# Tail softplus sums moved from the Vector queue to the GpSimd queue, and the Tensor queue's start of the first recurrent step reordered with per-chunk waits

A Trainium2 kernel in raw Bass, reviewed for correctness before it was run.

## The reference

~~~python
import numpy as np
import jax
import jax.numpy as jnp
def _softmax(x, axis=-1):
    return jax.nn.softmax(x, axis=axis)
def _gelu(x):
    return jax.nn.gelu(x, approximate=True)
def _silu(x):
    return jax.nn.silu(x)
def _sigmoid(x):
    return jax.nn.sigmoid(x)
def _layernorm(x, axis=-1, eps=1e-05):
    m = jnp.mean(x, axis=axis, keepdims=True)
    v = jnp.var(x, axis=axis, keepdims=True)
    return (x - m) / jnp.sqrt(v + eps)
def _scatter_add(tgt, idx, src, axis=0):
    return tgt.at[idx].add(src)
def _segment_sum(src, seg, n):
    return jax.ops.segment_sum(src, seg, n)
kernel_name = 'mk_cond_resid_d2_seqx_r2_b08f0a'
def setup_inputs(seed: int=0):
    np.random.seed(seed)
    _w = jnp.asarray
    def _rec_inputs():
        import jax
        import jax.numpy as jnp
        _rk = jax.random.key(seed)
        x = -0.0003929 + 0.9999 * jax.random.normal(jax.random.fold_in(_rk, 1), (128, 128, 512), jnp.float32)
        _lenS = 128 - jax.random.randint(jax.random.fold_in(_rk, 7), (128,), 0, max(1, 128 // 4) + 1, jnp.int32)
        _lenS2 = 128 - jax.random.randint(jax.random.fold_in(_rk, 8), (128,), 0, max(1, 128 // 4) + 1, jnp.int32)
        cond_1024 = 0.00061147 + 0.102565 * jax.random.normal(jax.random.fold_in(_rk, 11), (128, 512), jnp.float32)
        return (x, cond_1024)
    x, cond_1024 = _rec_inputs()
    def _L0_cond_setup():
        import jax, jax.numpy as jnp
        import numpy as np
        key = jax.random.key(seed)
        ks = jax.random.split(key, 8)
        B, L, D, N, K = (4, 2048, 512, 64, 4)
        return {'x': jax.random.normal(ks[0], (B, L, D), dtype=jnp.float32), 'conv_w': jax.random.normal(ks[1], (K, 1, D), dtype=jnp.float32) * 0.1, 'conv_b': jnp.zeros((D,), dtype=jnp.float32), 'Wp': jax.random.normal(ks[2], (D, 2 * N), dtype=jnp.float32) * (1.0 / np.sqrt(D)), 'bp': jnp.zeros((2 * N,), dtype=jnp.float32), 'Ws': jax.random.normal(ks[3], (D, N), dtype=jnp.float32) * (1.0 / np.sqrt(D)), 'bs': jnp.zeros((N,), dtype=jnp.float32), 'A_log': jax.random.normal(ks[4], (N,), dtype=jnp.float32) * 0.02, 'dt_log': jax.random.normal(ks[5], (N,), dtype=jnp.float32) * 0.02, 'Wo': jax.random.normal(ks[6], (N, D), dtype=jnp.float32) * (1.0 / np.sqrt(N)), 'bo': jnp.zeros((D,), dtype=jnp.float32)}
    _L0_cond_all = _L0_cond_setup()
    _L0_cond_in = {k: v for k, v in _L0_cond_all.items() if k in ('conv_b', 'Wp', 'bp', 'Ws', 'bs', 'A_log', 'dt_log', 'Wo', 'bo')}
    del _L0_cond_all
    def _L1_cond_setup():
        import jax, jax.numpy as jnp
        import numpy as np
        N, T, D, H = (128, 256, 512, 512)
        key = jax.random.key(seed)
        k1, k2, k3, k4 = jax.random.split(key, 4)
        x = jax.random.normal(k1, (N, T, D), dtype=jnp.float32)
        h0 = jax.random.normal(k2, (N, H), dtype=jnp.float32)
        Wx = jax.random.normal(k3, (D, H), dtype=jnp.float32) / np.sqrt(D)
        Wh = jax.random.normal(k4, (H, H), dtype=jnp.float32) / np.sqrt(H)
        b = jnp.zeros((H,), dtype=jnp.float32)
        return {'x': x, 'h0': h0, 'Wx': Wx, 'Wh': Wh, 'b': b}
    _L1_cond_all = _L1_cond_setup()
    _L1_cond_in = {k: v for k, v in _L1_cond_all.items() if k in ('Wx', 'Wh', 'b')}
    del _L1_cond_all
    return {'x': x, 'cond_1024': cond_1024, 'L0_cond_conv_b': _L0_cond_in['conv_b'], 'L0_cond_Wp': _L0_cond_in['Wp'], 'L0_cond_bp': _L0_cond_in['bp'], 'L0_cond_Ws': _L0_cond_in['Ws'], 'L0_cond_bs': _L0_cond_in['bs'], 'L0_cond_A_log': _L0_cond_in['A_log'], 'L0_cond_dt_log': _L0_cond_in['dt_log'], 'L0_cond_Wo': _L0_cond_in['Wo'], 'L0_cond_bo': _L0_cond_in['bo'], 'L1_cond_Wx': _L1_cond_in['Wx'], 'L1_cond_Wh': _L1_cond_in['Wh'], 'L1_cond_b': _L1_cond_in['b']}
def reference(x, cond_1024, L0_cond_conv_b, L0_cond_Wp, L0_cond_bp, L0_cond_Ws, L0_cond_bs, L0_cond_A_log, L0_cond_dt_log, L0_cond_Wo, L0_cond_bo, L1_cond_Wx, L1_cond_Wh, L1_cond_b):
    import jax
    import jax.numpy as jnp
    def _L0_cond_ref(x, conv_w, conv_b, Wp, bp, Ws, bs, A_log, dt_log, Wo, bo):
        import jax, jax.numpy as jnp
        import numpy as np
        B, L, D = x.shape
        K = conv_w.shape[0]
        N = Ws.shape[1]
        x_pad = jnp.pad(x, ((0, 0), (K - 1, 0), (0, 0)))
        conv = conv_b + sum((x_pad[:, k:k + L, :] * conv_w[k, 0] for k in range(K)))
        proj = conv @ Wp + bp
        B_t = jax.nn.softplus(proj[..., :N])
        C_t = jnp.tanh(proj[..., N:])
        u = x @ Ws + bs
        A = -jax.nn.softplus(A_log)
        dt = jax.nn.softplus(dt_log)
        decay = 1.0 + dt * A
        def step(state, inputs):
            u_t, b_t, c_t = inputs
            state = decay * state + dt * b_t * u_t
            return (state, c_t * state)
        init = jnp.zeros((B, N), dtype=x.dtype)
        xs = tuple((jnp.swapaxes(a, 0, 1) for a in (u, B_t, C_t)))
        _, ys = jax.lax.scan(step, init, xs, unroll=4)
        y = jnp.swapaxes(ys, 0, 1)
        return y @ Wo + bo
    def _L1_cond_ref(x, h0, Wx, Wh, b):
        import jax, jax.numpy as jnp
        import numpy as np
        N, T, D, H = (128, 256, 512, 512)
        xW = jnp.einsum('ntd,dh->tnh', x, Wx) + b
        def step(h, xw_t):
            h_next = jnp.tanh(h @ Wh + xw_t)
            return (h_next, h_next)
        _, hs = jax.lax.scan(step, h0, xW)
        return jnp.swapaxes(hs, 0, 1)
    x = x + _L0_cond_ref(x, cond_1024[:, None, :], L0_cond_conv_b, L0_cond_Wp, L0_cond_bp, L0_cond_Ws, L0_cond_bs, L0_cond_A_log, L0_cond_dt_log, L0_cond_Wo, L0_cond_bo)
    x = x + _L1_cond_ref(x, cond_1024, L1_cond_Wx, L1_cond_Wh, L1_cond_b)
    return x
_drawn_inputs = setup_inputs
def setup_inputs(seed=0):
    import zlib
    import numpy as np
    out = dict(_drawn_inputs(seed))
    spreads = {'L0_cond_conv_b': (0.0, 0.1),
     'L0_cond_bp': (0.0, 0.1),
     'L0_cond_bs': (0.0, 0.1),
     'L0_cond_bo': (0.0, 0.1),
     'L1_cond_b': (0.0, 0.1)}
    factors = {'L0_cond_A_log': 8.0, 'L0_cond_dt_log': 8.0}
    for name, (base, spread) in spreads.items():
        noise = np.random.default_rng([zlib.crc32(name.encode()), seed]).standard_normal(out[name].shape)
        drawn = base * np.exp(spread * noise) if base else spread * noise
        out[name] = jnp.asarray(drawn.astype(out[name].dtype))
    for name, factor in factors.items():
        out[name] = (out[name] * factor).astype(out[name].dtype)
    return out
~~~

## The kernel before

This version passed the check below.

~~~python
from contextlib import ExitStack
import concourse.bass as bass
from concourse import mybir
F32 = mybir.dt.float32
F32R = mybir.dt.float32r
U32 = mybir.dt.uint32
ALU = mybir.AluOpType
ACT = mybir.ActivationFunctionType
BATCH = 128
TIME = 128
D = 512
N = 64
P = 128
KC = D // P
RING = 16
CH = 4
PER_BANK = 4
LOADS = D // CH
BANKS = P // PER_BANK
G = 4
GROUPS = TIME // G
SOFT_SLOTS = 4
VECTORS = KC + 5
PAIRS = BANKS // 2
LAG = 3
DMA = 16
def wait(engine, sem, value):
    if not isinstance(value, int) or value > 0:
        engine.wait_ge(sem, value)
def build(nc, x_rev, x_dtb, hankel, h0_t, vectors, Wp, Ws, Wo, Wx, Wh, b, out):
    ctx = ExitStack()
    with ctx:
        def sb(stack, name, shape, dt=F32):
            return stack.enter_context(nc.sbuf_tensor(name, shape, dt))
        def sem(name):
            return ctx.enter_context(nc.semaphore(name))
        bank = [ctx.enter_context(nc.psum_tensor(f"bank{i}", [P, 512], F32)) for i in range(8)]
        CONV, TURN, PROJ = bank[0:4], bank[4:6] + bank[0:2], bank[2:4] + bank[6:8]
        ZB, HB, XB, UB = bank[0:2], bank[2:4], bank[6:8] + bank[4:6], bank[5]
        bc = sb(ctx, "bc", [P, TIME * BATCH])
        ident = sb(ctx, "ident", [P, P])
        wp_now = sb(ctx, "wp_now", [P, 2 * P + 1])
        turned = sb(ctx, "turned", [P, 4, 512])
        ws_f = turned[:, 2, 0:KC * N].rearrange("p (c n) -> p c n", c=KC)
        wo_f = turned[:, 3]
        vec = sb(ctx, "vec", [P, VECTORS])
        bo_c, bp_c, bs_c, logs = vec[:, 0:KC], vec[:, KC:KC + 2], vec[0:N, KC + 2:KC + 3], vec[:, KC + 3:KC + 5]
        rates = sb(ctx, "rates", [P, 4])
        rates_e = sb(ctx, "rates_e", [P, 2])
        ws_hl = sb(ctx, "ws_hl", [P, KC, 2 * N], F32R)
        wo_hi = sb(ctx, "wo_hi", [P, D], F32R)
        wo_lo = sb(ctx, "wo_lo", [P, D], F32R)
        with ExitStack() as first:
            t_ring = sb(first, "t_ring", [P, RING, CH, TIME])
            x_ring = sb(first, "x_ring", [P, RING, CH, BATCH])
            conv = sb(first, "conv", [P, TIME, P])
        wx_hi = sb(ctx, "wx_hi", [P, KC, D], F32R)
        wx_lo = sb(ctx, "wx_lo", [P, KC, D], F32R)
        wh_hi = sb(ctx, "wh_hi", [P, KC, D], F32R)
        wh_lo = sb(ctx, "wh_lo", [P, KC, D], F32R)
        with ExitStack() as splitting:
            w_f = sb(splitting, "w_f", [P, KC, D])
        x_hi = sb(ctx, "x_hi", [P, KC, G, BATCH], F32R)
        hT_hi = sb(ctx, "hT_hi", [P, KC, BATCH], F32R)
        hT_lo = sb(ctx, "hT_lo", [P, KC, BATCH], F32R)
        b_rows = sb(ctx, "b_rows", [P, D])
        h0_f = sb(ctx, "h0_f", [P, KC, BATCH])
        x_f = sb(ctx, "x_f", [P, 2, KC, G, BATCH])
        x_lo = sb(ctx, "x_lo", [P, KC, G, BATCH], F32R)
        x1_f = sb(ctx, "x1_f", [P, 2, KC, G, BATCH])
        x1_hi = sb(ctx, "x1_hi", [P, KC, G, BATCH], F32R)
        x1_lo = sb(ctx, "x1_lo", [P, KC, G, BATCH], F32R)
        h_f = sb(ctx, "h_f", [P, D])
        z_f = sb(ctx, "z_f", [P, D])
        u_lo = sb(ctx, "u_lo", [N, G * BATCH])
        u_sum = sb(ctx, "u_sum", [P, G * BATCH])
        c_f = sb(ctx, "c_f", [P, G * BATCH])
        v_f = sb(ctx, "v_f", [P, G, BATCH])
        s_f = sb(ctx, "s_f", [P, G, BATCH])
        y_f = sb(ctx, "y_f", [P, G * BATCH])
        y_hl = sb(ctx, "y_hl", [P, G * BATCH], F32R)
        soft = [x_f[:, 1, i].rearrange("p t b -> p (t b)") for i in range(SOFT_SLOTS)]
        def rows_of_b(par):
            return slice(N, P) if par else slice(0, N)
        def rows_of_c(par):
            return rows_of_b(1 - par)
        def f(ap):
            return ap.bitcast(F32)
        ring_loaded = [sem(f"ring_loaded{i}") for i in range(RING)]
        conv_done = sem("conv_done")
        conv_copied_act = sem("conv_copied_act")
        conv_copied_dve = sem("conv_copied_dve")
        turn_done = sem("turn_done")
        turn_copied = sem("turn_copied")
        wp_loaded = sem("wp_loaded")
        proj_done = sem("proj_done")
        proj_added = sem("proj_added")
        ident_zero = sem("ident_zero")
        ident_ready = sem("ident_ready")
        vec_loaded = sem("vec_loaded")
        ws_wo_loaded = sem("ws_wo_loaded")
        rate_step = sem("rate_step")
        rate_act = sem("rate_act")
        wo_scaled = sem("wo_scaled")
        wx_loaded = sem("wx_loaded")
        wh_loaded = sem("wh_loaded")
        late_loaded = sem("late_loaded")
        pool_step = sem("pool_step")
        weights_ready = sem("weights_ready")
        abs_ready = sem("abs_ready")
        abs_odd_ready = sem("abs_odd_ready")
        exp_ready = sem("exp_ready")
        ln_ready = sem("ln_ready")
        b_ready = sem("b_ready")
        x_loaded = [sem(f"x_loaded{i}") for i in range(2)]
        xhi_ready = sem("xhi_ready")
        xlo_ready = sem("xlo_ready")
        u_done = sem("u_done")
        ulo_ready = sem("ulo_ready")
        usum_ready = sem("usum_ready")
        c_ready = sem("c_ready")
        v_ready = sem("v_ready")
        s_ready = sem("s_ready")
        y_ready = sem("y_ready")
        yhi_ready = sem("yhi_ready")
        ylo_ready = sem("ylo_ready")
        wo_done = sem("wo_done")
        x1_ready = sem("x1_ready")
        x1hi_ready = sem("x1hi_ready")
        x1lo_ready = sem("x1lo_ready")
        z_done = sem("z_done")
        zsum_ready = sem("zsum_ready")
        h_ready = sem("h_ready")
        ht_done = sem("ht_done")
        hthi_ready = sem("hthi_ready")
        htlo_ready = sem("htlo_ready")
        out_ready = sem("out_ready")
        stored = [sem(f"stored{i}") for i in range(2)]
        def groups(engine, body):
            body(0, 0, True, False)
            body(1, 1, True, False)
            with engine.Fori(1, GROUPS // 2 - 1) as pair:
                body(2 * pair, 0, False, False)
                body(2 * pair + 1, 1, False, False)
            body(GROUPS - 2, 0, False, False)
            body(GROUPS - 1, 1, False, True)
        toeplitz = bass.AP(hankel.tensor, 0, [[1, P], [2 * P, D], [1, TIME]])
        block = ctx.enter_context(nc.Block())
        @block.sync
        def _(sp):
            def load_wp(c):
                rows = bass.ds(c * P, P)
                sp.dma_start(wp_now[:], Wp[rows, :]).then_inc(wp_loaded, DMA)
            def load_ring(n, slot):
                sp.dma_start(t_ring[:, slot], toeplitz[:, bass.ds(n * CH, CH), :]).then_inc(ring_loaded[slot], DMA)
                sp.dma_start(x_ring[:, slot], x_rev[:, bass.ds(n * CH, CH), :]).then_inc(ring_loaded[slot], DMA)
            for n in range(RING):
                load_ring(n, n)
                if n == 0:
                    sp.dma_start(vec[:], vectors).then_inc(vec_loaded, DMA)
                    sp.dma_start(wo_f, Wo).then_inc(ws_wo_loaded, DMA)
                    sp.dma_start(ws_f, Ws.rearrange("(c p) n -> p c n", p=P)).then_inc(ws_wo_loaded, DMA)
            load_wp(0)
            per_chunk = P // CH
            with sp.Fori(0, KC - 1) as c:
                for q in range(per_chunk):
                    sp.wait_ge(conv_done, BANKS * c + CH // PER_BANK * (q + 1))
                    load_ring(per_chunk * c + q + RING, q % RING)
                    if q == per_chunk - 1:
                        sp.wait_ge(proj_done, BANKS * (c + 1))
                        load_wp(c + 1)
            for q in range(per_chunk - RING):
                sp.wait_ge(conv_done, BANKS * (KC - 1) + CH // PER_BANK * (q + 1))
                load_ring(per_chunk * (KC - 1) + q + RING, q % RING)
            sp.wait_ge(conv_done, BANKS * KC)
            sp.dma_start(w_f[:], Wx.rearrange("(c p) n -> p c n", p=P)).then_inc(wx_loaded, DMA)
            def load_x(g, slot):
                sp.dma_start(x_f[:, slot], x_dtb[:, bass.ds(g * G, G), :].rearrange("(c p) t b -> p c t b", p=P))\
                  .then_inc(x_loaded[slot], DMA)
            load_x(0, 0)
            sp.dma_start(b_rows[:], b.partition_broadcast(P)).then_inc(late_loaded, DMA)
            sp.dma_start(h0_f[:], h0_t.rearrange("(c p) b -> p c b", p=P)).then_inc(late_loaded, DMA)
            sp.wait_ge(weights_ready, 3)
            sp.dma_start(w_f[:], Wh.rearrange("(c p) n -> p c n", p=P)).then_inc(wh_loaded, DMA)
            sp.wait_ge(b_ready, BANKS)
            load_x(1, 1)
            def stores_and_loads(g, par, first, last):
                if not (last or (isinstance(g, int) and g == GROUPS - 2)):
                    sp.wait_ge(x1_ready, KC * (g + 1))
                    load_x(g + 2, par)
                sp.wait_ge(out_ready, G * (g + 1))
                sp.dma_start(out[:, bass.ds(g * G, G), :].rearrange("(c p) t b -> p c t b", p=P), x1_f[:, par])\
                  .then_inc(stored[par], DMA)
            groups(sp, stores_and_loads)
            for par in range(2):
                sp.wait_ge(stored[par], DMA * GROUPS // 2)
        @block.gpsimd
        def _(pool):
            nc.gpsimd.memset(ident[:], 0.0).then_inc(ident_zero, 1)
            pool.wait_ge(ident_zero, 1)
            nc.gpsimd.affine_select(out=ident[:], in_=ident[:], compare_op=ALU.not_equal, fill=1.0, base=0,
                                    pattern=[[-1, P]], channel_multiplier=1).then_inc(ident_ready, 1)
            pool.wait_ge(ws_wo_loaded, 2 * DMA)
            nc.gpsimd.tensor_copy(ws_hl[:, :, 0:N], ws_f).then_inc(pool_step, 1)
            pool.wait_ge(wo_scaled, 1)
            nc.gpsimd.tensor_copy(wo_hi[:], wo_f).then_inc(pool_step, 1)
            pool.wait_ge(pool_step, 2)
            nc.gpsimd.tensor_tensor(ws_hl[:, :, N:2 * N], ws_f, f(ws_hl[:, :, 0:N]), ALU.subtract)\
              .then_inc(weights_ready, 1)
            nc.gpsimd.tensor_tensor(wo_lo[:], wo_f, f(wo_hi[:]), ALU.subtract).then_inc(weights_ready, 1)
            pool.wait_ge(conv_done, BANKS * KC)
            pool.wait_ge(wx_loaded, DMA)
            nc.gpsimd.tensor_copy(wx_hi[:], w_f[:]).then_inc(pool_step, 1)
            pool.wait_ge(pool_step, 3)
            nc.gpsimd.tensor_tensor(wx_lo[:], w_f[:], f(wx_hi[:]), ALU.subtract).then_inc(weights_ready, 1)
            pool.wait_ge(wh_loaded, DMA)
            nc.gpsimd.tensor_copy(wh_hi[:], w_f[:]).then_inc(pool_step, 1)
            pool.wait_ge(pool_step, 4)
            nc.gpsimd.tensor_tensor(wh_lo[:], w_f[:], f(wh_hi[:]), ALU.subtract).then_inc(weights_ready, 1)
            pool.wait_ge(late_loaded, 2 * DMA)
            nc.gpsimd.tensor_copy(hT_hi[:], h0_f[:]).then_inc(hthi_ready, 1)
            pool.wait_ge(weights_ready, 4)
            pool.wait_ge(x_loaded[0], DMA)
            nc.gpsimd.tensor_copy(x_hi[:], x_f[:, 0]).then_inc(xhi_ready, 1)
            pool.wait_ge(hthi_ready, 1)
            nc.gpsimd.tensor_tensor(hT_lo[:], h0_f[:], f(hT_hi[:]), ALU.subtract).then_inc(htlo_ready, 1)
            pool.wait_ge(turn_done, BANKS * KC)
            def x_rest(g, par):
                pool.wait_ge(xhi_ready, g + 1)
                nc.gpsimd.tensor_tensor(x_lo[:], x_f[:, par], f(x_hi[:]), ALU.subtract).then_inc(xlo_ready, 1)
            def x1_rest(g, par, chunks=range(KC)):
                for c in chunks:
                    pool.wait_ge(x1hi_ready, KC * g + c + 1)
                    nc.gpsimd.tensor_tensor(x1_lo[:, c], x1_f[:, par, c], f(x1_hi[:, c]), ALU.subtract)\
                      .then_inc(x1lo_ready, 1)
            x_rest(0, 0)
            x1_rest(0, 0, range(KC // 2, KC))
            x_rest(1, 1)
            with pool.Fori(0, GROUPS // 2 - 1) as pair:
                for g, par in ((2 * pair + 1, 1), (2 * pair + 2, 0)):
                    x_rest(g + 1, 1 - par)
                    x1_rest(g, par)
            x1_rest(GROUPS - 1, 1)
        @block.scalar
        def _(act):
            nc.scalar.preload_act_table_set("natural_log_exp_and_others")
            act.wait_ge(rate_step, 1)
            nc.scalar.activation(rates_e[:], rates[:, 0:2], ACT.Exp).then_inc(rate_act, 1)
            act.wait_ge(rate_act, 1)
            nc.scalar.activation(rates[:, 2:4], rates_e[:], ACT.Ln, bias=1.0).then_inc(rate_act, 1)
            def copy_conv(c):
                with act.Fori(0, BANKS // 4) as i:
                    m = 4 * i
                    for k in (0, 2):
                        act.wait_ge(conv_done, BANKS * c + m + k + 1)
                        nc.scalar.copy(conv[:, :, bass.ds((m + k) * PER_BANK, PER_BANK)],
                                       CONV[k][:].rearrange("p (d l) -> p l d", d=PER_BANK)).then_inc(conv_copied_act, 1)
                act.wait_ge(wp_loaded, DMA * (c + 1))
            def copy_turned(c, m, k):
                act.wait_ge(turn_done, BANKS * c + m + k + 1)
                nc.scalar.activation(turned[:, k], TURN[k][:], ACT.Identity, bias=wp_now[:, 2 * P:2 * P + 1])\
                  .then_inc(turn_copied, 1)
            act.wait_ge(weights_ready, 2)
            with act.Fori(0, KC - 1) as c:
                copy_conv(c)
                with act.Fori(0, BANKS // 4) as i:
                    for k in range(4):
                        copy_turned(c, 4 * i, k)
            nc.scalar.preload_act_table_set("natural_log_exp_and_others")
            copy_conv(KC - 1)
            def u_copy(g):
                act.wait_ge(u_done, g + 1)
                nc.scalar.copy(u_lo[:], UB[N:P, :]).then_inc(ulo_ready, 1)
            def tanh_c(g, par):
                wait(act, y_ready, g)
                cols = bass.ds(g * (G * BATCH), G * BATCH)
                nc.scalar.activation(c_f[N:P, :], bc[rows_of_c(par), cols], ACT.Tanh).then_inc(c_ready, 1)
            def soft_abs_odd(q, slot):
                n = 2 * q + 1
                act.wait_ge(proj_added, BANKS * (KC - 1) + n + 1)
                nc.scalar.activation(slot[N:P, :], bc[N:P, bass.ds(n * 512, 512)], ACT.Abs).then_inc(abs_odd_ready, 1)
            def soft_exp(q, slot):
                act.wait_ge(abs_ready, q + 1)
                act.wait_ge(abs_odd_ready, q + 1)
                nc.scalar.activation(slot, slot, ACT.Exp, scale=-1.0).then_inc(exp_ready, 1)
            def soft_ln(q, slot):
                act.wait_ge(exp_ready, q + 1)
                nc.scalar.activation(slot, slot, ACT.Ln, bias=1.0).then_inc(ln_ready, 1)
            def pair(q, i, soft_too):
                m = 2 * q - (2 * i) % 4
                copy_turned(KC - 1, m, (2 * i) % 4)
                if soft_too:
                    soft_exp(q - 3, soft[(i - 3) % 4])
                copy_turned(KC - 1, m, (2 * i) % 4 + 1)
                if soft_too:
                    soft_ln(q - 3, soft[(i - 3) % 4])
                    soft_abs_odd(q - 2, soft[(i - 2) % 4])
            for q in range(3):
                pair(q, q, False)
            soft_abs_odd(0, soft[0])
            pair(3, 3, True)
            with act.Fori(1, PAIRS // 4) as j:
                for i in range(4):
                    pair(4 * j + i, i, True)
            for q in range(PAIRS - 3, PAIRS):
                if q == PAIRS - 1:
                    u_copy(0)
                soft_exp(q, soft[q % 4])
                soft_ln(q, soft[q % 4])
                if q < PAIRS - 1:
                    soft_abs_odd(q + 1, soft[(q + 1) % 4])
            def split_x(g, par):
                act.wait_ge(x_loaded[par], DMA * ((g - par) // 2 + 1) if isinstance(g, int) else (g - par) * (DMA // 2) + DMA)
                wait(act, u_done, g)
                nc.scalar.copy(x_hi[:], x_f[:, par]).then_inc(xhi_ready, 1)
            def y_copy(g):
                act.wait_ge(y_ready, g + 1)
                wait(act, wo_done, KC * g)
                nc.scalar.copy(y_hl[N:P, :], y_f[N:P, :]).then_inc(yhi_ready, 1)
            def x1_copy(g, par):
                for c in range(KC):
                    act.wait_ge(x1_ready, KC * g + c + 1)
                    nc.scalar.copy(x1_hi[:, c], x1_f[:, par, c]).then_inc(x1hi_ready, 1)
            tanh_c(0, 0)
            y_copy(0)
            x1_copy(0, 0)
            split_x(1, 1)
            def steps(g, par, first, last):
                for s in range(G):
                    t = g * G + s
                    act.wait_ge(zsum_ready, t + 1)
                    nc.scalar.activation(h_f[:], z_f[:], ACT.Tanh).then_inc(h_ready, 1)
                    if s == 2 and not last:
                        y_copy(g + 1)
                    act.wait_ge(ht_done, t + 1)
                    nc.scalar.copy(hT_hi[:], HB[s % 2][:].rearrange("p (c b) -> p c b", c=KC)).then_inc(hthi_ready, 1)
                    if last:
                        continue
                    if s == 0:
                        u_copy(g + 1)
                        tanh_c(g + 1, 1 - par)
                    if s == 2:
                        x1_copy(g + 1, 1 - par)
                    if s == 1 and not (isinstance(g, int) and g == GROUPS - 2):
                        split_x(g + 2, par)
            groups(act, steps)
        @block.vector
        def _(dve):
            dve.wait_ge(vec_loaded, DMA)
            nc.vector.scalar_tensor_tensor(out=rates[:, 0:2], in0=logs, scalar=-1.0, in1=logs, op0=ALU.mult, op1=ALU.min)\
              .then_inc(rate_step, 1)
            dve.wait_ge(rate_act, 2)
            nc.vector.scalar_tensor_tensor(out=rates_e[:], in0=logs, scalar=0.0, in1=rates[:, 2:4], op0=ALU.max, op1=ALU.add)\
              .then_inc(rate_step, 1)
            dve.wait_ge(rate_step, 2)
            nc.vector.tensor_tensor(rates[:, 0:1], rates_e[:, 0:1], rates_e[:, 1:2], ALU.mult).then_inc(rate_step, 1)
            dve.wait_ge(ws_wo_loaded, 2 * DMA)
            nc.vector.tensor_scalar(wo_f, wo_f, rates_e[:, 1:2], None, ALU.mult).then_inc(wo_scaled, 1)
            dve.wait_ge(rate_step, 3)
            nc.vector.tensor_scalar(rates[:, 1:2], rates[:, 0:1], -1.0, 1.0, ALU.mult, ALU.add).then_inc(rate_step, 1)
            decay = rates[N:P, 1:2]
            for par in range(2):
                nc.vector.tensor_copy(bc[:].rearrange("p (g two c) -> p two g c", two=2, c=G * BATCH)[:, par],
                                      bp_c[:, par:par + 1].to_broadcast([P, GROUPS // 2, G * BATCH]))
            def copy_conv(c):
                with dve.Fori(0, BANKS // 4) as i:
                    m = 4 * i
                    for k in (1, 3):
                        dve.wait_ge(conv_done, BANKS * c + m + k + 1)
                        nc.vector.tensor_copy(conv[:, :, bass.ds((m + k) * PER_BANK, PER_BANK)],
                                              CONV[k][:].rearrange("p (d l) -> p l d", d=PER_BANK))\
                          .then_inc(conv_copied_dve, 1)
            def add_proj(c, m, k):
                dve.wait_ge(proj_done, BANKS * c + m + k + 1)
                cols = bass.ds((m + k) * 512, 512)
                nc.vector.tensor_tensor(bc[:, cols], PROJ[k][:], bc[:, cols], ALU.add).then_inc(proj_added, 1)
            with dve.Fori(0, KC - 1) as c:
                copy_conv(c)
                with dve.Fori(0, BANKS // 4) as i:
                    for k in range(4):
                        add_proj(c, 4 * i, k)
            copy_conv(KC - 1)
            def soft_abs_even(q, slot):
                n = 2 * q
                dve.wait_ge(proj_added, BANKS * (KC - 1) + n + 1)
                nc.vector.tensor_scalar(slot[0:N, :].bitcast(U32), bc[0:N, bass.ds(n * 512, 512)].bitcast(U32),
                                        0x7fffffff, None, ALU.bitwise_and).then_inc(abs_ready, 1)
            def soft_sum(q, par, slot):
                dve.wait_ge(ln_ready, q + 1)
                rows = rows_of_b(par)
                v = bc[rows, bass.ds((2 * q + par) * 512, 512)]
                nc.vector.scalar_tensor_tensor(out=v, in0=v, scalar=0.0, in1=slot[rows, :], op0=ALU.max, op1=ALU.add)\
                  .then_inc(b_ready, 1)
            def pair(q, i, soft_too):
                for par in range(2):
                    add_proj(KC - 1, 2 * q - (2 * i) % 4, (2 * i) % 4 + par)
                    if par == 0:
                        soft_abs_even(q, soft[i])
                    if soft_too:
                        soft_sum(q - 2, par, soft[(i - 2) % 4])
            for q in range(4):
                pair(q, q, q >= 2)
            with dve.Fori(1, PAIRS // 4) as j:
                for i in range(4):
                    pair(4 * j + i, i, True)
            for par in range(2):
                soft_sum(PAIRS - 2, par, soft[(PAIRS - 2) % 4])
            def u_to_v(g, par):
                dve.wait_ge(ulo_ready, g + 1)
                rows = rows_of_b(par)
                nc.vector.scalar_tensor_tensor(out=u_sum[rows, :], in0=UB[0:N, :], scalar=bs_c, in1=u_lo[:],
                                               op0=ALU.add, op1=ALU.add).then_inc(usum_ready, 1)
                dve.wait_ge(usum_ready, g + 1)
                cols = bass.ds(g * (G * BATCH), G * BATCH)
                nc.vector.tensor_tensor(v_f[N:P].rearrange("p t b -> p (t b)"), u_sum[rows, :], bc[rows, cols], ALU.mult)\
                  .then_inc(v_ready, 1)
                dve.wait_ge(v_ready, g + 1)
            def state(g, s):
                if isinstance(g, int) and g == 0 and s == 0:
                    nc.vector.tensor_copy(s_f[N:P, 0], v_f[N:P, 0]).then_inc(s_ready, 1)
                else:
                    dve.wait_ge(s_ready, G * g + s)
                    nc.vector.scalar_tensor_tensor(out=s_f[N:P, s], in0=s_f[N:P, (s - 1) % G], scalar=decay,
                                                   in1=v_f[N:P, s], op0=ALU.mult, op1=ALU.add).then_inc(s_ready, 1)
            def state_to_y(g):
                dve.wait_ge(s_ready, G * (g + 1))
                dve.wait_ge(c_ready, g + 1)
                nc.vector.tensor_tensor(y_f[N:P, :], s_f[N:P].rearrange("p t b -> p (t b)"), c_f[N:P, :], ALU.mult)\
                  .then_inc(y_ready, 1)
            def y_rest(g):
                dve.wait_ge(yhi_ready, g + 1)
                nc.vector.tensor_tensor(y_hl[0:N, :], y_f[N:P, :], f(y_hl[N:P, :]), ALU.subtract).then_inc(ylo_ready, 1)
            def x1_sum(g, par, chunks):
                if 0 in chunks:
                    if isinstance(g, int):
                        wait(dve, stored[par], DMA * ((g - par) // 2))
                    else:
                        dve.wait_ge(stored[par], (g - par) * (DMA // 2))
                for c in chunks:
                    dve.wait_ge(wo_done, KC * g + c + 1)
                    nc.vector.scalar_tensor_tensor(out=x1_f[:, par, c].rearrange("p t b -> p (t b)"), in0=XB[c][:],
                                                   scalar=bo_c[:, c:c + 1],
                                                   in1=x_f[:, par, c].rearrange("p t b -> p (t b)"),
                                                   op0=ALU.add, op1=ALU.add).then_inc(x1_ready, 1)
            u_to_v(0, 0)
            for s in range(G):
                state(0, s)
            for par in range(2):
                soft_sum(PAIRS - 1, par, soft[(PAIRS - 1) % 4])
            state_to_y(0)
            y_rest(0)
            x1_sum(0, 0, range(KC))
            for c in range(KC // 2):
                dve.wait_ge(x1hi_ready, c + 1)
                nc.vector.tensor_tensor(x1_lo[:, c], x1_f[:, 0, c], f(x1_hi[:, c]), ALU.subtract).then_inc(x1lo_ready, 1)
            def steps(g, par, first, last):
                for s in range(G):
                    t = g * G + s
                    turned_h = HB[s % 2][:].rearrange("p (c b) -> p c b", c=KC)
                    dve.wait_ge(z_done, t + 1)
                    nc.vector.tensor_tensor(z_f[:], ZB[s % 2][:], b_rows[:], ALU.add).then_inc(zsum_ready, 1)
                    if s == 2 and not last:
                        y_rest(g + 1)
                    dve.wait_ge(hthi_ready, t + 2)
                    nc.vector.tensor_tensor(hT_lo[:], turned_h, f(hT_hi[:]), ALU.subtract).then_inc(htlo_ready, 1)
                    if s == 2 and not last:
                        x1_sum(g + 1, 1 - par, range(0, 2))
                    nc.vector.tensor_tensor(x1_f[:, par, :, s, :], turned_h, x1_f[:, par, :, s, :], ALU.add)\
                      .then_inc(out_ready, 1)
                    if last:
                        continue
                    if s == 0:
                        u_to_v(g + 1, 1 - par)
                        state(g + 1, 0)
                        state(g + 1, 1)
                    if s == 1:
                        state(g + 1, 2)
                        state(g + 1, 3)
                        state_to_y(g + 1)
                    if s == 2:
                        x1_sum(g + 1, 1 - par, range(2, KC))
            groups(dve, steps)
        @block.tensor
        def _(pe):
            pe.wait_ge(ident_ready, 1)
            def convolution(c):
                for d in range(P):
                    slot, m = (d // CH) % RING, d // PER_BANK
                    if d % CH == 0:
                        pe.wait_ge(ring_loaded[slot], 2 * DMA * (P // CH // RING) * c + 2 * DMA * (d // CH // RING + 1))
                    if d % PER_BANK == 0 and m >= 4:
                        if m % 2 == 0:
                            pe.wait_ge(conv_copied_act, BANKS // 2 * c + (m - 4) // 2 + 1)
                        else:
                            pe.wait_ge(conv_copied_dve, BANKS // 2 * c + (m - 4) // 2 + 1)
                    mm = nc.tensor.matmul(CONV[m % 4][:, bass.ts(d % PER_BANK, TIME)], x_ring[:, slot, d % CH],
                                          t_ring[:, slot, d % CH], start=True, stop=True)
                    if d % PER_BANK == PER_BANK - 1:
                        mm.then_inc(conv_done, 1)
            def projection(c):
                pe.wait_ge(conv_copied_act, BANKS // 2 * (c + 1))
                pe.wait_ge(conv_copied_dve, BANKS // 2 * (c + 1))
                pe.wait_ge(wp_loaded, DMA * (c + 1))
                for m in range(BANKS + LAG):
                    if m < BANKS:
                        for i in range(PER_BANK):
                            mm = nc.tensor.transpose(TURN[m % 4][:, bass.ts(i, P)], conv[:, m * PER_BANK + i], ident[:])
                        mm.then_inc(turn_done, 1)
                    if m >= LAG:
                        n = m - LAG
                        pe.wait_ge(turn_copied, BANKS * c + n + 1)
                        if n >= 4:
                            pe.wait_ge(proj_added, BANKS * c + n - 3)
                        nc.tensor.matmul(PROJ[n % 4][:], wp_now[:, bass.ts(n % 2, P)], turned[:, n % 4], start=True, stop=True)\
                          .then_inc(proj_done, 1)
            with pe.Fori(0, KC - 1) as c:
                convolution(c)
                projection(c)
                pe.wait_ge(proj_added, BANKS * (c + 1) - 2)
            convolution(KC - 1)
            projection(KC - 1)
            def u_first(g):
                pe.wait_ge(xhi_ready, g + 1)
                wait(pe, x1_ready, KC * g)
                for k in range(KC):
                    nc.tensor.matmul(UB[:], ws_hl[:, k], x_hi[:, k], start=(k == 0), stop=False)
            def u_second(g):
                pe.wait_ge(xlo_ready, g + 1)
                for k in range(KC):
                    mm = nc.tensor.matmul(UB[:], ws_hl[:, k], x_lo[:, k], start=False, stop=(k == KC - 1))
                mm.then_inc(u_done, 1)
            def wo_product(g):
                pe.wait_ge(yhi_ready, g + 1)
                pe.wait_ge(ylo_ready, g + 1)
                for c in range(KC):
                    nc.tensor.matmul(XB[c][:], wo_hi[:, bass.ts(c, P)], y_hl[:], start=True, stop=False)
                    nc.tensor.matmul(XB[c][:], wo_lo[:, bass.ts(c, P)], y_hl[:], start=False, stop=True)\
                      .then_inc(wo_done, 1)
            def z_first(s):
                z = ZB[s % 2][:]
                for k in range(KC):
                    nc.tensor.matmul(z, x1_hi[:, k, s], wx_hi[:, k], start=(k == 0), stop=False)
                    nc.tensor.matmul(z, x1_hi[:, k, s], wx_lo[:, k], start=False, stop=False)
            def z_second(s, stop=False):
                z = ZB[s % 2][:]
                for k in range(KC):
                    mm = nc.tensor.matmul(z, x1_lo[:, k, s], wx_hi[:, k], start=False, stop=stop and k == KC - 1)
                return mm
            def z_recur(t, s, stop=True):
                z = ZB[s % 2][:]
                pe.wait_ge(hthi_ready, t + 1)
                for k in range(KC):
                    nc.tensor.matmul(z, hT_hi[:, k], wh_hi[:, k], start=False, stop=False)
                    nc.tensor.matmul(z, hT_hi[:, k], wh_lo[:, k], start=False, stop=False)
                pe.wait_ge(htlo_ready, t + 1)
                for k in range(KC):
                    mm = nc.tensor.matmul(z, hT_lo[:, k], wh_hi[:, k], start=False, stop=stop and k == KC - 1)
                return mm
            pe.wait_ge(weights_ready, 2)
            u_first(0)
            u_second(0)
            wo_product(0)
            u_first(1)
            pe.wait_ge(weights_ready, 4)
            pe.wait_ge(x1hi_ready, KC)
            z_first(0)
            z_recur(0, 0, stop=False)
            pe.wait_ge(x1lo_ready, KC)
            z_second(0, stop=True).then_inc(z_done, 1)
            def steps(g, par, first, last):
                for s in range(G):
                    t = g * G + s
                    end = last and s == G - 1
                    ahead = (s + 1) % G
                    if not end:
                        if ahead == 0:
                            pe.wait_ge(x1hi_ready, KC * (g + 2))
                        z_first(ahead)
                    pe.wait_ge(h_ready, t + 1)
                    for k in range(KC):
                        mm = nc.tensor.transpose(HB[s % 2][:, bass.ts(k, P)], h_f[:, bass.ts(k, P)], ident[:])
                    mm.then_inc(ht_done, 1)
                    if end:
                        continue
                    if s == 0 and not last:
                        u_second(g + 1)
                    if s == 3 and not (isinstance(g, int) and g == GROUPS - 2):
                        u_first(g + 2)
                    if ahead == 0:
                        pe.wait_ge(x1lo_ready, KC * (g + 2))
                    z_second(ahead)
                    if s == 2 and not last:
                        wo_product(g + 1)
                    z_recur(t + 1, ahead).then_inc(z_done, 1)
            groups(pe, steps)
def kernel(**inputs):
    import numpy as np
    import concourse.bacc as bacc
    from concourse.bass_utils import run_bass_kernel_spmd
    x = np.asarray(inputs["x"])
    cond = np.asarray(inputs["cond_1024"])
    zeros = np.zeros((D, TIME - 1), cond.dtype)
    Wp, bp, bo = (np.asarray(inputs[name]) for name in ("L0_cond_Wp", "L0_cond_bp", "L0_cond_bo"))
    other = np.r_[N:P, 0:N]
    def halves(a):
        return np.concatenate([a, a], axis=0)
    arrays = {
        "x_rev": x.transpose(1, 2, 0)[::-1],
        "x_dtb": x.transpose(2, 1, 0),
        "hankel": np.concatenate([zeros, cond[::-1].T, zeros[:, :1]], axis=1),
        "h0_t": cond.T,
        "vectors": np.concatenate([bo.reshape(KC, P).T, np.stack([bp, bp[other]], axis=1),
                                   np.stack([halves(inputs[name]) for name in
                                             ("L0_cond_bs", "L0_cond_A_log", "L0_cond_dt_log")], axis=1)], axis=1),
        "Wp": np.concatenate([Wp, Wp[:, other], np.asarray(inputs["L0_cond_conv_b"])[:, None]], axis=1),
        "Ws": inputs["L0_cond_Ws"],
        "Wo": halves(inputs["L0_cond_Wo"]),
        "Wx": inputs["L1_cond_Wx"],
        "Wh": inputs["L1_cond_Wh"],
        "b": inputs["L1_cond_b"],
    }
    arrays = {name: np.ascontiguousarray(a) for name, a in arrays.items()}
    nc = bacc.Bacc("TRN2", target_bir_lowering=False, num_devices=1)
    args = {
        name: nc.dram_tensor(name, a.shape, mybir.dt.from_np(a.dtype), kind="ExternalInput").ap()
        for name, a in arrays.items()
    }
    out = nc.dram_tensor("out", (D, TIME, BATCH), F32, kind="ExternalOutput").ap()
    build(nc, **args, out=out)
    result = run_bass_kernel_spmd(nc, [arrays], core_ids=[0])
    return result.results[0]["out"].transpose(2, 1, 0)
~~~

## The change

The change shortens the stretch between the last projection and the first recurrent step. The last two pairs of softplus sums move from the Vector engine to GpSimd, so the Vector engine can go straight to the first state group. On the Tensor engine, the first step's high-part x1 products and its recurrent products are issued before `u_first(1)`. `z_first` now waits for each high-part chunk of x1 as it arrives instead of for all four.

~~~diff
--- before.py
+++ after.py
@@ -224,8 +224,14 @@
             nc.gpsimd.tensor_copy(x_hi[:], x_f[:, 0]).then_inc(xhi_ready, 1)
             pool.wait_ge(hthi_ready, 1)
             nc.gpsimd.tensor_tensor(hT_lo[:], h0_f[:], f(hT_hi[:]), ALU.subtract).then_inc(htlo_ready, 1)
             pool.wait_ge(turn_done, BANKS * KC)
+            def soft_sum(q, par, slot):
+                pool.wait_ge(ln_ready, q + 1)
+                rows = rows_of_b(par)
+                v = bc[rows, bass.ds((2 * q + par) * 512, 512)]
+                nc.gpsimd.scalar_tensor_tensor(out=v, in0=v, scalar=0.0, in1=slot[rows, :], op0=ALU.max, op1=ALU.add)\
+                  .then_inc(b_ready, 1)
             def x_rest(g, par):
                 pool.wait_ge(xhi_ready, g + 1)
                 nc.gpsimd.tensor_tensor(x_lo[:], x_f[:, par], f(x_hi[:]), ALU.subtract).then_inc(xlo_ready, 1)
             def x1_rest(g, par, chunks=range(KC)):
@@ -233,8 +239,11 @@
                     pool.wait_ge(x1hi_ready, KC * g + c + 1)
                     nc.gpsimd.tensor_tensor(x1_lo[:, c], x1_f[:, par, c], f(x1_hi[:, c]), ALU.subtract)\
                       .then_inc(x1lo_ready, 1)
             x_rest(0, 0)
+            for q in (PAIRS - 2, PAIRS - 1):
+                for par in range(2):
+                    soft_sum(q, par, soft[q % 4])
             x1_rest(0, 0, range(KC // 2, KC))
             x_rest(1, 1)
             with pool.Fori(0, GROUPS // 2 - 1) as pair:
                 for g, par in ((2 * pair + 1, 1), (2 * pair + 2, 0)):
@@ -402,10 +411,8 @@
                 pair(q, q, q >= 2)
             with dve.Fori(1, PAIRS // 4) as j:
                 for i in range(4):
                     pair(4 * j + i, i, True)
-            for par in range(2):
-                soft_sum(PAIRS - 2, par, soft[(PAIRS - 2) % 4])
             def u_to_v(g, par):
                 dve.wait_ge(ulo_ready, g + 1)
                 rows = rows_of_b(par)
                 nc.vector.scalar_tensor_tensor(out=u_sum[rows, :], in0=UB[0:N, :], scalar=bs_c, in1=u_lo[:],
@@ -444,10 +451,8 @@
                                                    op0=ALU.add, op1=ALU.add).then_inc(x1_ready, 1)
             u_to_v(0, 0)
             for s in range(G):
                 state(0, s)
-            for par in range(2):
-                soft_sum(PAIRS - 1, par, soft[(PAIRS - 1) % 4])
             state_to_y(0)
             y_rest(0)
             x1_sum(0, 0, range(KC))
             for c in range(KC // 2):
@@ -535,11 +540,13 @@
                 for c in range(KC):
                     nc.tensor.matmul(XB[c][:], wo_hi[:, bass.ts(c, P)], y_hl[:], start=True, stop=False)
                     nc.tensor.matmul(XB[c][:], wo_lo[:, bass.ts(c, P)], y_hl[:], start=False, stop=True)\
                       .then_inc(wo_done, 1)
-            def z_first(s):
+            def z_first(s, after=None):
                 z = ZB[s % 2][:]
                 for k in range(KC):
+                    if after is not None:
+                        pe.wait_ge(x1hi_ready, after + k + 1)
                     nc.tensor.matmul(z, x1_hi[:, k, s], wx_hi[:, k], start=(k == 0), stop=False)
                     nc.tensor.matmul(z, x1_hi[:, k, s], wx_lo[:, k], start=False, stop=False)
             def z_second(s, stop=False):
                 z = ZB[s % 2][:]
@@ -559,24 +566,21 @@
             pe.wait_ge(weights_ready, 2)
             u_first(0)
             u_second(0)
             wo_product(0)
+            pe.wait_ge(weights_ready, 4)
+            z_first(0, after=0)
+            z_recur(0, 0, stop=False)
             u_first(1)
-            pe.wait_ge(weights_ready, 4)
-            pe.wait_ge(x1hi_ready, KC)
-            z_first(0)
-            z_recur(0, 0, stop=False)
             pe.wait_ge(x1lo_ready, KC)
             z_second(0, stop=True).then_inc(z_done, 1)
             def steps(g, par, first, last):
                 for s in range(G):
                     t = g * G + s
                     end = last and s == G - 1
                     ahead = (s + 1) % G
                     if not end:
-                        if ahead == 0:
-                            pe.wait_ge(x1hi_ready, KC * (g + 2))
-                        z_first(ahead)
+                        z_first(ahead, after=KC * (g + 1) if ahead == 0 else None)
                     pe.wait_ge(h_ready, t + 1)
                     for k in range(KC):
                         mm = nc.tensor.transpose(HB[s % 2][:, bass.ts(k, P)], h_f[:, bass.ts(k, P)], ident[:])
                     mm.then_inc(ht_done, 1)
~~~

## The check

The check is the build for the chip, then a run in the instruction-level simulator with its race detector on. The run must end, and the outputs must be finite and agree with the reference within bounds. The ways it can end:

A. it passes
B. a data race: two accesses to the same memory (SBUF, PSUM or DRAM) that nothing orders, a PSUM bank conflict among them
C. a semaphore race: a wait that different increments can meet, or an increment or clear that is not ordered with a wait and can change what the wait sees
D. deadlock or hang: instructions wait on each other for ever, whether the build finds the cycle, the simulator stops, or the run times out
E. NaN or inf turns up in an output or on the way
F. wrong values: finite, but they differ from the reference by more than the check allows
G. a read of memory that was never written or still holds another tile's data, or an access out of bounds
H. the build refuses the kernel: no space, an operand or instruction that the hardware rules do not allow, or a check of the builder such as low-precision accumulation
I. the chip stops the program with an error

## The review, before the run

**b_ready counts.** `PAIRS` is 16. The Vector loop runs `soft_sum` for q = 0 and 1 in the static part and q = 2..13 in `Fori(1, PAIRS // 4)`, giving 28 increments. GpSimd adds q = 14 and 15, giving 4. The only wait, `sp.wait_ge(b_ready, BANKS)`, needs all 32. Two engines feeding one semaphore is harmless when the wait is for the total; `x1lo_ready` already works this way for group 0.

**bc, GpSimd side.** `pool.wait_ge(ln_ready, q + 1)` follows ACT's Ln and Exp, which follow `abs_ready`, `abs_odd_ready` and ACT's wait on `proj_added`. For q = 15 that wait is 96 + 32 = 128, the last `add_proj`. So the Vector writes, the even-block read and ACT's odd-block read all precede the in-place write. ACT's tanh reads the other partition half.

**bc, later reads.** `u_to_v` reads blocks 28..31 only from group 27's steps on. GpSimd runs its sums before `x1_rest(0, 0, ...)`. Those increments feed `pe.wait_ge(x1lo_ready, KC)`, then `z_done`, then the Vector engine. A second path is `b_ready`, `load_x(1, 1)`, `split_x(1, 1)`, `u_done`, `ulo_ready`.

**soft slots.** 14 % 4 = 2 and 15 % 4 = 3 match ACT's slots. `load_x(1, 1)` overwrites `x_f[:, 1]` only after all 32 sums. The Vector engine's dropped waits on `ln_ready` 15 and 16 stay implied by `ulo_ready` 1 and `c_ready` 1.

**Deadlock.** `x_rest(0, 0)` precedes the new sums on GpSimd, so `u_second(0)` and `u_copy(0)` can proceed and ACT reaches Ln 16. `z_first(0, after=0)` needs only `x1_copy(0, 0)`, which comes from `wo_product(0)`, issued earlier. `u_first(1)` needs `split_x(1, 1)`, which needs the four GpSimd sums; nothing there waits on `u_first(1)`. No cycle.

**x1hi waits.** `after=KC * (g + 1)` with `after + k + 1` runs from 4g + 5 to 4g + 8, ending at the old `KC * (g + 2)`. For the first step they are 1..4. `after=0` is not None, so the waits are issued. ACT alone increments, and each wait covers the chunk that is read.

**PSUM.** `ZB[0]` is bank 0, whose last ACT reader (`TURN[2]`) is covered by the `turn_copied` wait. `UB` shares bank 5 with `XB[3]`; `u_first(1)` keeps its wait for `x1_ready` 4. Opening z before `u_first(1)` puts two groups in different banks, so neither clears the other's accumulate bits. In later trips `ZB[0]` has been read before `h_ready`.

**Numerics and shapes.** Same formula, fp32, 64 × 512 operands, both SBUF inputs starting on the same partition. GpSimd touches no PSUM here.

**Least trust: `nc.gpsimd.scalar_tensor_tensor(...)`.** This is a new kind of instruction for that queue. Before the change GpSimd ran only `memset`, `affine_select`, `tensor_copy` and `tensor_tensor`; every `scalar_tensor_tensor` ran on the Vector engine. The Trainium skill's "GPSIMD Engine Reference" explains that each opcode there needs its own entry in a software dispatcher. It names `tensor_tensor`, `iota`, `memset` and `tensor_copy`, but not this fused three-operand form, which appears only on the Vector page. A shared builder method would not prove that the back end accepts the opcode on this queue. No line closes this suspicion; an engine check at build time would stop the kernel before any simulation. A form to try, if this queue takes a max there, is `tensor_tensor` with a prepared zero tile for the max, then `tensor_tensor` add, with a semaphore between.

The accesses traced above are ordered, so the outcome rests first on whether that instruction is legal on GpSimd.

Chances: A 41%, B 4%, C 2%, D 2%, E 0.5%, F 1%, G 1%, H 48%, I 0.5%.

Forecast: H.

## The result

The version was refused by the build.

~~~text
ValueError: I-771: Engine Pool is invalid for TensorScalarPtr instruction. Must be DVE. A scalar_tensor_tensor runs only on the Vector engine (DVE), and the compiler refuses the program. Use nc.vector.scalar_tensor_tensor
  line 633, in kernel: build(nc, **args, out=out)
  line 197, in build: @block.gpsimd
  line 245, in _: soft_sum(q, par, soft[q % 4])
  line 232, in soft_sum: nc.gpsimd.scalar_tensor_tensor(out=v, in0=v, scalar=0.0, in1=slot[rows, :], op0=ALU.max, op1=ALU.add)\
~~~

## The repair

A later version passed the same check. Against the failing version:

~~~diff
--- before.py
+++ after.py
@@ -111,7 +111,9 @@
         abs_odd_ready = sem("abs_odd_ready")
         exp_ready = sem("exp_ready")
         ln_ready = sem("ln_ready")
+        max_ready = sem("max_ready")
         b_ready = sem("b_ready")
+        last_b_ready = sem("last_b_ready")
         x_loaded = [sem(f"x_loaded{i}") for i in range(2)]
         xhi_ready = sem("xhi_ready")
         xlo_ready = sem("xlo_ready")
@@ -182,7 +184,8 @@
             sp.dma_start(h0_f[:], h0_t.rearrange("(c p) b -> p c b", p=P)).then_inc(late_loaded, DMA)
             sp.wait_ge(weights_ready, 3)
             sp.dma_start(w_f[:], Wh.rearrange("(c p) n -> p c n", p=P)).then_inc(wh_loaded, DMA)
-            sp.wait_ge(b_ready, BANKS)
+            sp.wait_ge(b_ready, BANKS - 2)
+            sp.wait_ge(last_b_ready, 2)
             load_x(1, 1)
             def stores_and_loads(g, par, first, last):
                 if not (last or (isinstance(g, int) and g == GROUPS - 2)):
@@ -225,12 +228,17 @@
             pool.wait_ge(hthi_ready, 1)
             nc.gpsimd.tensor_tensor(hT_lo[:], h0_f[:], f(hT_hi[:]), ALU.subtract).then_inc(htlo_ready, 1)
             pool.wait_ge(turn_done, BANKS * KC)
+            def soft_max(q, par):
+                pool.wait_ge(abs_odd_ready if par else abs_ready, q + 1)
+                pool.wait_ge(max_ready if par else xlo_ready, 1)
+                v = bc[rows_of_b(par), bass.ds((2 * q + par) * 512, 512)]
+                nc.gpsimd.tensor_scalar(v, v, 0.0, None, ALU.max).then_inc(max_ready, 1)
             def soft_sum(q, par, slot):
                 pool.wait_ge(ln_ready, q + 1)
-                rows = rows_of_b(par)
-                v = bc[rows, bass.ds((2 * q + par) * 512, 512)]
-                nc.gpsimd.scalar_tensor_tensor(out=v, in0=v, scalar=0.0, in1=slot[rows, :], op0=ALU.max, op1=ALU.add)\
-                  .then_inc(b_ready, 1)
+                pool.wait_ge(max_ready, 2)
+                wait(pool, last_b_ready, par)
+                v = bc[rows_of_b(par), bass.ds((2 * q + par) * 512, 512)]
+                nc.gpsimd.tensor_tensor(v, v, slot[rows_of_b(par), :], ALU.add).then_inc(last_b_ready, 1)
             def x_rest(g, par):
                 pool.wait_ge(xhi_ready, g + 1)
                 nc.gpsimd.tensor_tensor(x_lo[:], x_f[:, par], f(x_hi[:]), ALU.subtract).then_inc(xlo_ready, 1)
@@ -240,9 +248,11 @@
                     nc.gpsimd.tensor_tensor(x1_lo[:, c], x1_f[:, par, c], f(x1_hi[:, c]), ALU.subtract)\
                       .then_inc(x1lo_ready, 1)
             x_rest(0, 0)
-            for q in (PAIRS - 2, PAIRS - 1):
-                for par in range(2):
-                    soft_sum(q, par, soft[q % 4])
+            for par in range(2):
+                soft_max(PAIRS - 1, par)
+            for par in range(2):
+                soft_sum(PAIRS - 1, par, soft[(PAIRS - 1) % 4])
+            pool.wait_ge(last_b_ready, 2)
             x1_rest(0, 0, range(KC // 2, KC))
             x_rest(1, 1)
             with pool.Fori(0, GROUPS // 2 - 1) as pair:
@@ -453,7 +463,9 @@
             for s in range(G):
                 state(0, s)
             state_to_y(0)
+            soft_sum(PAIRS - 2, 0, soft[(PAIRS - 2) % 4])
             y_rest(0)
+            soft_sum(PAIRS - 2, 1, soft[(PAIRS - 2) % 4])
             x1_sum(0, 0, range(KC))
             for c in range(KC // 2):
                 dve.wait_ge(x1hi_ready, c + 1)
~~~

## Which parts matter

Each of these was run through the same check:

- only the part of the repair at lines 114 to 115 (from `b_ready = sem("b_ready")`) of the failing version: was refused by the build, as before
- only the part of the repair at lines 456 to 457 (from `y_rest(0)`) of the failing version: was refused by the build, as before
- the repair without its part at lines 185 to 185 (from `sp.wait_ge(b_ready, BANKS)`) of the failing version: deadlocked ("DeadlockException: Deadlock detected! / simulate(): machine quiescent with 11 timeline(s) still parked — deadlock: /   core 0 I-1165: parked on SemWait { wait: SyncWait { sync_type: semaphore, id: 144, ant_name: Some("x_loaded1"), wait_mode: sem_ge_imm, wait_value: Some(16), wait_reg: None }, receive_overhead_ns: 4 }")
- the repair without its part at lines 243 to 245 (from `for q in (PAIRS - 2, PAIRS - 1):`) of the failing version: deadlocked ("DeadlockException: Deadlock detected! / simulate(): machine quiescent with 11 timeline(s) still parked — deadlock: /   core 0 I-1166: parked on SemWait { wait: SyncWait { sync_type: semaphore, id: 144, ant_name: Some("x_loaded1"), wait_mode: sem_ge_imm, wait_value: Some(16), wait_reg: None }, receive_overhead_ns: 4 }")
- the repair without its part at lines 456 to 457 (from `y_rest(0)`) of the failing version: deadlocked ("DeadlockException: Deadlock detected! / simulate(): machine quiescent with 11 timeline(s) still parked — deadlock: /   core 0 I-1166: parked on SemWait { wait: SyncWait { sync_type: semaphore, id: 144, ant_name: Some("x_loaded1"), wait_mode: sem_ge_imm, wait_value: Some(16), wait_reg: None }, receive_overhead_ns: 4 }")

## Why

**The fault.** The change adds a `soft_sum` helper to the GpSimd block. Its only compute instruction is `nc.gpsimd.scalar_tensor_tensor(out=v, in0=v, scalar=0.0, in1=slot[rows, :], op0=ALU.max, op1=ALU.add)`. The build turns that call into a `TensorScalarPtr` instruction and checks the engine: "Engine Pool is invalid for TensorScalarPtr instruction. Must be DVE". The traceback runs from `build` through `@block.gpsimd` and `soft_sum(q, par, soft[q % 4])` to this line. In code order the first call is q = `PAIRS - 2`, par 0. The build stops there, so nothing is simulated. Shapes, ordering and counts play no part. The same call with the same kind of operands was accepted on `nc.vector` in the earlier version.

**What removes it.** The rewritten helpers replace the fused call. `soft_max` issues `nc.gpsimd.tensor_scalar(v, v, 0.0, None, ALU.max)`, and `soft_sum` issues `nc.gpsimd.tensor_tensor(v, v, slot[rows_of_b(par), :], ALU.add)`. Together they compute the same max and add in two instructions that the build accepts on this engine. This is a real cure: the repaired kernel ran and matched the reference. That hunk was not run alone. The two single parts that were run, the new semaphore declarations and the two Vector calls, were refused as before, because the fused GpSimd call was still there.

**What only supports the new form.** Splitting one instruction in two brings new ordering.
- The max can now overwrite `bc` before Ln is done, so `soft_max` waits on `abs_ready` or `abs_odd_ready`, whose instructions read the old values. In the failing version `ln_ready` implied both.
- `pool.wait_ge(max_ready, 2)` puts each sum after both maxes.

The repair also gives pair 14 back to the Vector engine and counts GpSimd's two sums on `last_b_ready`. The Vector engine then makes 28 + 2 = 30 `b_ready` increments, which is `BANKS - 2`.

Three runs show that these pieces must go together. In the sync block the `b_ready` wait (with the `last_b_ready` wait after it in the repair) stands before `load_x(1, 1)`, which increments `x_loaded[1]`. In the scalar block `split_x(1, 1)` stands after `x1_copy(0, 0)` and waits for `x_loaded[1]` to reach 16. In each run the scalar engine waits for a load that the sync engine never issues:
- With the old `sp.wait_ge(b_ready, BANKS)`, the semaphore stops at 30 and the wait needs 32.
- With the old GpSimd loop, `soft_max` is never called. `max_ready` stays 0, the first `soft_sum` parks, and `last_b_ready` never reaches 2.
- Without the two Vector calls for pair 14, `b_ready` stops at 28 and the wait needs 30.

These deadlocks belong to incomplete repairs, not to the failing version, whose 28 + 4 increments meet its wait for 32.

**Unrelated.** The Tensor engine's reorder and the `after=` waits in `z_first` are untouched by the repair and pass with it.

**Not settled.** Whether a separate `last_b_ready`, the `xlo_ready` wait in `soft_max` or the final `pool.wait_ge(last_b_ready, 2)` is needed: not run. Whether pair 14 could also stay on GpSimd in the two-instruction form: not run. Whether the failing version's ordering would have passed the race detector: not run.

## On a chip

The fault reaches no chip, because the tool message says the compiler refuses the program. Nothing shown tells what GpSimd would do with a `TensorScalarPtr` of this form if one were forced through.

## The review in hindsight

The review chose H and named the exact line. The deciding step was to list what the GpSimd queue ran before ("only `memset`, `affine_select`, `tensor_copy` and `tensor_tensor`") and to note that "every `scalar_tensor_tensor` ran on the Vector engine". It then refused to take the shared builder method as proof: "No line closes this suspicion".

The evidence was of absence only, and the chances of 48% against 41% reflect that. The code held no line that settled legality either way.

The suggested form asked for "`tensor_tensor` with a prepared zero tile for the max". The repair shows the zero tile is unnecessary: `nc.gpsimd.tensor_scalar` with an immediate 0.0 is accepted. Placed behind the existing `ln_ready` wait, the repair's max and add would need no further wait for the absolute-value reads of `bc`. The repair issues its max ahead of that wait, so each max waits for the read of its own block, on `abs_ready` or `abs_odd_ready`.

The `b_ready` count of 28 + 4 is right by the code, but the refused build never tested it. The review's clearance of the Tensor queue's reorder is borne out, since the repaired version passes with it unchanged.

## What to carry to other kernels

When work moves from one engine to another, list the instruction kinds the target queue already runs and treat any new kind as unproven, even if the builder method exists there. A `scalar_tensor_tensor` runs only on the Vector engine; on GpSimd the same max-and-add was accepted as `tensor_scalar` followed by `tensor_tensor`. After splitting a fused in-place instruction, order the earlier first half against readers of the old data. Recount every semaphore total whose increments changed engine: each partial repair here that got past the build and left a total short deadlocked.
